# A change to a kernel

A Trainium2 kernel in raw Bass. Each change is traced through the code before it is run; then its result is given, and at the end why.

## The inputs

From the reference program:

~~~python
kernel_name = 'mk_adaln_attn_ffn_d1_seqx_r8_28af5c'
~~~

The reference program's inputs, by name, type and shape:

~~~text
x: float32 [16, 128, 128]
cond_1024: float32 [16, 128]
L0_cond_gate_w: float32 [384, 4]
L0_cond_gate_b: float32 [4]
L0_cond_time_w: float32 [128, 8]
L0_cond_time_b: float32 [8]
L0_cond_ew1: float32 [4, 128, 512]
L0_cond_eb1: float32 [4, 512]
L0_cond_ew2: float32 [4, 512, 128]
L0_cond_eb2: float32 [4, 128]
L0_cond_sw1: float32 [128, 512]
L0_cond_sb1: float32 [512]
L0_cond_sw2: float32 [512, 128]
L0_cond_sb2: float32 [128]
L0_attn_in_proj_w: float32 [772, 128]
L0_attn_conv_w: float32 [512, 4]
L0_attn_conv_b: float32 [512]
L0_attn_dt_bias: float32 [4]
L0_attn_A_log: float32 [4]
L0_attn_D: float32 [4]
L0_attn_norm_w: float32 [256]
L0_attn_out_proj_w: float32 [128, 256]
L0_cond2_weight_matrix: float32 [256, 128]
L0_cond2_W_proj: float32 [128, 128]
L0_cond2_b_proj: float32 [128]
L0_ffn_w1: float32 [512, 128]
L0_ffn_b1: float32 [512]
L0_ffn_w2: float32 [128, 512]
L0_ffn_b2: float32 [128]
~~~

## The kernel

This version passes the check below. Parts that the changes do not touch are left out, as marked.

~~~python
import concourse.bass as bass
from concourse import mybir
from contextlib import ExitStack
import math
class Order:
    def __init__(self, eng, sem):
        self.eng, self.sem, self.count = eng, sem, 0
    def step(self, ins):
        self.count += 1
        ins.then_inc(self.sem, 1)
        return self.count
    def wait(self, mark=None):
        self.eng.wait_ge(self.sem, self.count if mark is None else mark)
    def link(self, ins):
        self.step(ins)
        self.wait()
def build(nc, x, cond, gate_w, gate_b, time_w, time_b, ew1, eb1, ew2, eb2, sw1, sb1, sw2, sb2,
# ... lines 18 to 21 left out
    f16 = mybir.dt.float16
    ALU = mybir.AluOpType
    ACT = mybir.ActivationFunctionType
    AX = mybir.AxisListType
    P = 128
    B, L, DM = x.shape
    E = gate_w.shape[1]
    H = sw1.shape[1]
    HC = H // P
    DI = out_w.shape[1]
    JI = DI // P
    NH = dt_bias.shape[0]
    HD = DI // NH
# ... lines 35 to 39 left out
    GB = 4
    NG = B // GB
    GT = GB * L
    GP = GB // 2
    L3 = L // 3
    EPS = 1e-5
    MAGIC = 1.5 * 2.0 ** 23
    K = 2
    U = GB * K
    GR = GB * NH
    XS, WS, CS, IS = 8.0, 1024.0, 8.0, 64.0
    XC = JI
    ctx = ExitStack()
    with ctx:
        def sb(name, shape, dt=f32):
            return ctx.enter_context(nc.sbuf_tensor(name, shape, dt))
        def sem(name):
            return ctx.enter_context(nc.semaphore(name))
        bank = [ctx.enter_context(nc.psum_tensor(f"bank{i}", [P, 512], f32)) for i in range(8)]
        dA_dram = nc.dram_tensor("dA_dram", [NG - 1, GR * L], f32).ap()
        x_tok = sb("x_tok", [P, B, DM])
# ... lines 61 to 65 left out
        res = sb("res", [P, B, DM])
        up_nat = sb("up_nat", [P, E + 1, H])
# ... lines 68 to 74 stand in the diff
        b2_parts = sb("b2_parts", [NR, DM], f16)
        C_SB1 = 0
        C_CB = C_SB1 + HC
        C_PB = C_CB + JC
        C_NW = C_PB + 1
        C_COND = C_NW + JI
        C_END = C_COND + B
# ... lines 82 to 90 stand in the diff
        TAP0 = X0 + DI
        BC = CD - DI
        in_hi = sb("in_hi", [P, TAP0 + KW * BC], f16)
# ... lines 94 to 113 left out
        ident = sb("ident", [P, P])
        identb = sb("identb", [P, P], bf16)
        ident4 = sb("ident4", [P, NH, L])
# ... lines 117 to 150 stand in the diff
        hid_s = sb("hid_s", [P, 2, HC, GT])
        hid = sb("hid", [P, 4, HC * L])
# ... lines 153 to 159 left out
        xD = sb("xD", [P, JI, GT])
        xbc = sb("xbc", [P, JC, GT])
        g_sb = sb("g_sb", [P, GT])
# ... lines 163 to 168 stand in the diff
        r_grp = sb("r_grp", [P, GB, DM])
# ... lines 170 to 174 left out
        uw_rows = sb("uw_rows", [96, P], bf16)
# ... lines 176 to 197 left out
        h_sq = sb("h_sq", [P, F])
# ... lines 199 to 219 stand in the diff
        def col(c, n=1):
            return cols[:, c:c + n]
        IN_PARTS = ((slice(0, X0), bank[7][:, 0:X0]), (slice(X0, TAP0), bank[6][:, DI:2 * DI]),
# ... lines 223 to 235 left out
        def batches(p=None):
            return range(GB) if p is None else range(2 * p, 2 * p + 2)
# ... lines 238 to 241 left out
        def pair_cols(p):
            return slice(p * 2 * L, (p + 1) * 2 * L)
        block = ctx.enter_context(nc.Block())
        @block.sync
        def _(sp):
            for g in range(NG):
# ... lines 248 to 259 stand in the diff
                    sp.dma_start(dst, src).then_inc(s["bias_in"], 16)
            for dst, src in ((in_nat[:, :, :], in_w[0:6 * P, :].rearrange("(c p) d -> p c d", p=P)),
# ... lines 262 to 293 left out
            sp.wait_ge(s["out_sent"], 16 * (LAST + GP))
        @block.gpsimd
        def _(pool):
            order = Order(pool, s["p_order"])
            order.link(pool.memset(ident[:, :], 0.0))
            order.link(pool.affine_select(out=ident[:, :], in_=ident[:, :], compare_op=ALU.not_equal, fill=1.0,
                                          base=0, pattern=[[-1, P]], channel_multiplier=1))
            pool.sem_inc(s["ident_ready"], 1)
# ... lines 302 to 315 stand in the diff
            order.step(pool.affine_select(out=mask[:, 1:2], in_=mask[:, 1:2], compare_op=ALU.is_gt, fill=0.0,
# ... lines 317 to 334 stand in the diff
            pool.sem_inc(s["consts"], 1)
            def bias_weights(g):
                if g:
                    pool.wait_ge(s["down_s_done"], g)
                pool.tensor_tensor(w_mask_T[:, :, :],
                                   w_T[:, g * GB:(g + 1) * GB].unsqueeze(2).broadcast_to([NR, GB, L]),
                                   mask_T[:, :].unsqueeze(1).broadcast_to([NR, GB, L]), ALU.mult)\
                    .then_inc(s["w_mask_T_ready"], 1)
# ... lines 343 to 372 left out
            def add_b2(g):
                pool.wait_ge(s["r_grp_ready"], (g + 1) * GB)
                pool.tensor_tensor(res[:, g * GB:(g + 1) * GB, :], r_grp[:, :, :],
                                   b2_sb[:, :].unsqueeze(1).broadcast_to([P, GB, DM]), ALU.add)\
                    .then_inc(s["res_b2_ready"], 1)
            def quant_power(g, k, p=None):
                pool.wait_ge(s[f"ssq{k + 1}"], g * GB + batches(p).stop)
                order.link(pool.tensor_scalar(ms[:, g % 2, k, span(p)], ssq[:, g % 2, k, span(p)], EPS * (DM, F)[k], None,
# ... lines 381 to 392 stand in the diff
            for k in range(KW):
# ... lines 394 to 421 left out
        def _(act):
# ... lines 423 to 425 left out
            for src, c in small:
                act.dma_start(rows[c:c + src.shape[0], :], src).then_inc(s["rows_in"], 16)
# ... lines 428 to 459 stand in the diff
                    act.wait_ge(s["down_s_done"], g - 1)
                act.activation(hid_s[:, g % 2, c, :], shared_bank(g, c)[:, :], ACT.Gelu_apprx_tanh, bias=col(C_SB1 + c),
# ... lines 462 to 467 stand in the diff
                for c in range(HC):
                    at = slice(c * L, (c + 1) * L)
                    ins = act.activation(hid[:, u % 4, at], bank[u % 2][:, at], ACT.Gelu_apprx_tanh,
                                         bias=slot_bias[:, b, k, c:c + 1], scale=1.0 / (XS * WS))
                ins.then_inc(s["gelu_done"], 1)
            def copy_shared(g):
                act.wait_ge(s["down_s_done"], g + 1)
# ... lines 475 to 486 left out
            def magnitudes():
                act.wait_ge(s["ffn_in"], 64)
                act.activation(wabs[:, 0, :], w1_nat[:, :, :].rearrange("p c d -> p (c d)"), ACT.Abs,
                               accum_out=wsum[:, 0:1]).then_inc(s["abs_done"], 1)
# ... lines 491 to 552 left out
            def squares_1(g, p=None):
                act.wait_ge(s["e_ready"], done(g, p))
                for b in batches(p):
                    act.activation(e_sq[:, b * DM:(b + 1) * DM], e_grp[:, b, :], ACT.Square,
                                   accum_out=ssq[:, g % 2, 0, b:b + 1])\
# ... lines 558 to 570 left out
            def squares_2(g, b):
# ... lines 572 to 574 left out
                act.activation(h_sq[:, :], h_of(g)[:, b, :], ACT.Square,
                               accum_out=ssq[:, g % 2, 1, b:b + 1]).then_inc(s["ssq2"], 1)
            def copy_q2_T(g, b):
# ... lines 578 to 580 left out
                act.activation(q2_T[:, b, :], ffn_bank(g, b)[:, :], ACT.Copy, bias=-MAGIC).then_inc(s["q2T_ready"], 1)
            def condition():
                act.wait_ge(s["u_psum"], 1)
# ... lines 584 to 590 stand in the diff
            in_first(1)
# ... lines 592 to 689 left out
        def _(dve):
# ... lines 691 to 698 left out
            def x_second(g):
                dve.wait_ge(s["x_hi_ready"], g + 1)
                at = slice(g * GT, (g + 1) * GT)
                v.scalar_tensor_tensor(out=x_lo[:, at], in0=bank[X_BANK[g]][:, :], scalar=XS, in1=x_hi[:, at],
                                       op0=ALU.mult, op1=ALU.subtract).then_inc(s["x_lo_ready"], 1)
            def up_second(e):
                dve.wait_ge(s["up_hi_ready"], 1 if e == E else e + 2)
# ... lines 706 to 801 stand in the diff
                order.wait(w_slot_at)
                at = bank[2 + p][:, :].rearrange("q (b k d) -> q b k d", k=K, d=DM)
                first = []
                for k in range(K):
                    for b in range(2):
                        if k:
                            order.wait(first[b])
# ... lines 809 to 826 left out
            def out_weights():
# ... lines 828 to 830 left out
                for h in range(NH):
                    lo = h % 2 * HD
# ... lines 833 to 929 left out
            def gate_y(g, p):
                dve.wait_ge(s["z_ready"], (g + 1) * JI)
                dve.wait_ge(s["y_psum"], g * GB + 2 * p + 2)
                if g:
                    dve.wait_ge(s["out_proj_psum"], g)
                    dve.wait_ge(s["y_sq_ready"], g * GP)
                at = pair_cols(p)
                y = bank[4 + p][:, :].rearrange("q (j n) -> q j n", j=JI)
                if g < LAST:
                    dve.wait_ge(s["xD_ready"], g + 1)
# ... lines 940 to 945 stand in the diff
                v.tensor_scalar(y_ms[:, span(p)], src, 1.0 / DI, EPS, ALU.mult, ALU.add).then_inc(s["ms_ready"], 1)
            def add_residual(g, p=None):
                dve.wait_ge(s["out_proj_psum"], done(g, p))
                dve.wait_ge(s["yr_ready"], done(g, p))
# ... lines 950 to 1045 left out
            for g in range(NG):
# ... lines 1047 to 1082 left out
                gate_y(g, 1)
                if f >= 0:
# ... lines 1085 to 1091 stand in the diff
                    round_2(f, 1)
                    whole_2(f, 0)
# ... lines 1094 to 1175 left out
        def _(pe):
            mm, tr = pe.matmul, pe.transpose
            def transpose_tokens(g):
                pe.wait_ge(x_in[g], 16)
# ... lines 1180 to 1200 stand in the diff
                return mm(dst, w_lo, m_hi, start=False, stop=True)
            def shared_up(g, c):
                if c >= 2 and g:
                    pe.wait_ge(s["gelu_s_done"], g * HC + c - 1)
                elif g:
                    pe.wait_ge(s["gelu_done"], (g - 1) * U + U - 1 + c)
                elif c == 3:
                    pe.wait_ge(s["gelu_s_done"], 1)
                w = slice(E * H + c * P, E * H + (c + 1) * P)
# ... lines 1210 to 1230 stand in the diff
                elif g:
                    pe.wait_ge(s["z_ready"], (g - 1) * JI + u + 1)
                else:
                    pe.wait_ge(s["gelu_s_done"], (HC, 2)[u])
                at = slice(g * GT + u // K * L, g * GT + (u // K + 1) * L)
                for c in range(HC):
                    w = bass.ds(e_at[u] + c * P, P)
                    ins = three(bank[u % 2][:, c * L:(c + 1) * L], up_hi[:, w], up_lo[:, w],
                                x_hi[:, at], x_lo[:, at])
                ins.then_inc(s["up_done"], 1)
            def slot_down(g, u, e_at):
# ... lines 1242 to 1250 left out
                dst = bank[2 + p][:, u % 4 * DM:(u % 4 + 1) * DM]
# ... lines 1252 to 1340 left out
            def heads(g, b):
# ... lines 1342 to 1349 left out
                for h in range(NH):
                    lo = h % 2 * HD
# ... lines 1352 to 1356 left out
            def out_proj(g, p):
                pe.wait_ge(s["y_g_ready"], g * GP + p + 1)
                to = bank[p] if g == LAST else bank[4][:, pair_cols(p)]
                for b in range(2):
                    at = slice((2 * p + b) * L, (2 * p + b + 1) * L)
                    for j in range(JI):
                        ins = mm(to[:, b * DM:(b + 1) * DM], y_g[:, j, at], out_T[:, j, :],
                                 start=(j == 0), stop=(j == JI - 1))
                if p == GP - 1 or g == LAST:
                    ins.then_inc(s["out_proj_psum"], 1)
# ... lines 1367 to 1377 stand in the diff
                        for j in range(JI):
                            ins = mm(bank[p][:, 2 * DM + b % 2:2 * DM + b % 2 + 1], y_sq[:, j, b * L:(b + 1) * L],
                                     ones[:, 0:1], start=(j == 0), stop=(j == JI - 1))
                ins.then_inc(s["ss_psum"], 1)
            def transpose_r(g, p=None):
                pe.wait_ge(s["r_grp_ready"], g * GB + batches(p).stop)
# ... lines 1384 to 1447 left out
            def ffn_down(g, p=None):
# ... lines 1449 to 1452 left out
                for n, b in enumerate(batches(p)):
                    if p is not None:
                        pe.wait_ge(s["q2T_ready"], g * GB + b + 1)
                    for c in range(FC):
                        ins = mm(bank[7 if p is None else 6 + p][:, n * DM:(n + 1) * DM], q2_T[:, b, c * L:(c + 1) * L],
                                 w2_qT[:, c, :], start=(c == 0), stop=(c == FC - 1))
# ... lines 1459 to 1489 stand in the diff
                tr(bank[7][:, j * P:(j + 1) * P], in_nat[:, j, :], ident[:, :])
            tr(bank[7][:, DI:DI + NH], in_nat_dt[:, :], ident[0:NH, 0:NH]).then_inc(s["in_psum"], 1)
            for j in range(JI):
                tr(bank[6][:, j * P:(j + 1) * P], out_nat[:, j * P:(j + 1) * P], ident[:, :])
# ... lines 1494 to 1502 stand in the diff
            transpose_tap(0)
# ... lines 1504 to 1527 left out
            for g in range(NG):
# ... lines 1529 to 1550 left out
                e_at = slot_experts(e)
# ... lines 1552 to 1555 left out
                    ffn_up(f, 2)
# ... lines 1557 to 1564 stand in the diff
                    mm(bank[6][0:B, 0:P], u_T[:, :], mix_sb[:, 0, :], start=True, stop=True).then_inc(s["uw_psum"], 1)
                slot_up(e, 2, e_at)
# ... lines 1567 to 1574 left out
                slot_down(e, 2, e_at)
                slot_up(e, 5, e_at)
# ... lines 1577 to 1584 stand in the diff
                if f >= 0:
# ... lines 1586 to 1674 left out
~~~

## The check

Each version is built for the chip and then run in the instruction-level simulator with its race detector on. The run must end, and the outputs must be finite and agree with the reference within bounds. A version can fail by a data race, a semaphore race, a deadlock, NaN or inf, wrong values, a read of memory that it has not written, or a refusal by the build. The simulator fills memory that was never written with NaN and refuses most reads of bytes that still belong to an earlier tile.

## Change 1, to the kernel above

~~~diff
--- before.py
+++ after.py
@@ -68,7 +68,8 @@
         up_hi = sb("up_hi", [P, (E + 1) * H], f16)
         up_lo = sb("up_lo", [P, (E + 1) * H], f16)
         down = sb("down", [P, (E + 1) * HC * DM])
-        eb1_rows = sb("eb1_rows", [E, H])
+        eb1_rows = sb("eb1_rows", [E * HC, P])
+        eb1_cols = sb("eb1_cols", [P, E, HC])
         NR = 64 + E + 1
         b2_rows = sb("b2_rows", [NR, DM])
         b2_first = sb("b2_first", [NR, DM], f16)
@@ -82,9 +83,9 @@
         rows = sb("rows", [C_END, P])
         cols = sb("cols", [P, C_END])
         gate_w_sb = sb("gate_w_sb", [P, 3, E])
-        gate_b_sb = sb("gate_b_sb", [B, E])
+        gate_b_sb = sb("gate_b_sb", [P, E])
         time_w_sb = sb("time_w_sb", [P, 2 * E])
-        time_b_sb = sb("time_b_sb", [B, 2 * E])
+        time_b_sb = sb("time_b_sb", [P, 2 * E])
         in_nat = sb("in_nat", [P, 6, DM])
         in_nat_dt = sb("in_nat_dt", [NH, DM])
         X0 = DI + NH
@@ -117,34 +118,32 @@
         ones = sb("ones", [P, P])
         select = sb("select", [96, B], bf16)
         part = sb("part", [P, 1])
-        lower = sb("lower", [B, E, E])
-        number = sb("number", [B, 2, E])
+        below = sb("below", [P, E, E])
+        number = sb("number", [1, E])
         mask = sb("mask", [P, E + 1])
         mask_rows = sb("mask_rows", [P, NR])
         mask_T = sb("mask_T", [NR, P])
+        regions = sb("regions", [P, 3])
         minus_half = sb("minus_half", [P, GB])
-        thirds = sb("thirds", [P, B, 3])
-        agg = sb("agg", [P, 3, B])
         cond_silu = sb("cond_silu", [P, B])
-        mod = sb("mod", [B, 2 * E])
-        gl = sb("gl", [B, E])
-        gmax = sb("gmax", [B, 1])
-        gsum = sb("gsum", [B, 1])
-        prob = sb("prob", [B, E])
-        gt = sb("gt", [B, E, E])
-        eq = sb("eq", [B, E, E])
-        rank = sb("rank", [B, E])
-        pick = sb("pick", [B, K, E])
-        w_all = sb("w_all", [B, E + 1])
-        sent = sb("sent", [B, K * E + K])
-        spread = sb("spread", [B, B, K * E + K])
-        picked = sb("picked", [B, K, E])
-        w_tok = sb("w_tok", [P, B * K, E])
+        mod = sb("mod", [P, B, 2 * E])
+        gl = sb("gl", [P, B, E])
+        gmax = sb("gmax", [P, B])
+        prob = sb("prob", [P, B, E])
+        gsum = sb("gsum", [P, B])
+        gtop = sb("gtop", [P, B])
+        rank = sb("rank", [P, B, E])
+        numbers = sb("numbers", [1, B, K, E])
+        first_col = sb("first_col", [1, B * K])
+        offset = sb("offset", [1, B * K], mybir.dt.int32)
+        pick = sb("pick", [P, B, K, E])
+        w_all = sb("w_all", [P, B, E + 1])
+        w_tok = sb("w_tok", [P, B, E])
+        w_pick = sb("w_pick", [P, B, K, E])
         w_slot = sb("w_slot", [P, B, K])
-        offset = sb("offset", [1, B * K], mybir.dt.int32)
-        pick_T = sb("pick_T", [E, K, B])
-        w_first = sb("w_first", [B, E + 1], f16)
-        w_rows = sb("w_rows", [B, NR])
+        w_own = sb("w_own", [NR, B, E + 1])
+        w_row = sb("w_row", [NR, B])
+        w_first = sb("w_first", [NR, B], f16)
         w_T = sb("w_T", [NR, B])
         w_mask_T = sb("w_mask_T", [NR, GB, L], f16)
         slot_bias = sb("slot_bias", [P, B, K, HC])
@@ -163,6 +162,10 @@
         x_dt = sb("x_dt", [P, GB, DI])
         mixer = sb("mixer", [P, GB, NH * L])
         y_g = sb("y_g", [P, JI, GT])
+        time_prod = mixer[:, 0, 0:2 * E * B].rearrange("p (b n) -> p b n", n=2 * E)
+        gate_prod = mixer[:, 1, 0:3 * E * B].rearrange("p (j b e) -> p j b e", j=3, e=E)
+        gt = mixer[:, 2, 0:B * E * E].rearrange("p (b e n) -> p b e n", e=E, n=E)
+        bias_prod = mixer[:, 3, 0:GB * K * HC * E].rearrange("p (u c e) -> p u c e", c=HC, e=E)
         y_sq = sb("y_sq", [P, JI, GT])
         y_ms = sb("y_ms", [P, GB])
         y_r = sb("y_r", [P, GB])
@@ -199,21 +202,22 @@
         q2 = sb("q2", [P, GB, F], bf16)
         q2_T = sb("q2_T", [P, GB, F], bf16)
         y_out = sb("y_out", [P, GB, DM])
-        names = """proj_in shared_in experts_in down_s_in downs_in bias_in in_in ffn_in gate_in mix_in rows_in
+        names = """proj_in shared_in experts_in down_s_in downs_in bias_in in_in ffn_in gate_in mix_in rows_in eb1_in
             dA_out dA_in out_sent v_order p_order ident_ready consts
-            x_T_psum thirds_ready x_hi_ready x_lo_ready cols_psum cols_ready agg_ready silu_ready gate_psum gl_ready
-            prob_exp spread_ready sent_psum offset_ready sent_ready w_rows_ready gate_T_psum gate_T_ready slot_bias_psum slot_bias_ready
+            x_T_psum x_hi_ready x_lo_ready cols_psum cols_ready regions_ready regions_psum silu_ready time_prod_ready mod_psum
+            gate_prod_ready gate_psum gl_ready prob_exp offset_ready w_T_ready slot_bias_ready consts_psum
             w_mask_T_ready up_hi_ready up_lo_ready u_psum u_ready uw_psum uw_ready
             up_s_done gelu_s_done up_done gelu_done down_s_done down_done y_s_copied y_added res_ready
             c_T_psum c_hi_ready c_lo_ready dt_psum dt_in dt_exp dt_w dt_ln dt_mul dA_ready dA_T_psum dA_row_ready dA_psum D_diag_ready
             in_psum in_hi_ready in_ready in_tap_ready out_ready
             abs_done sum_psum wmean_ready w_q_ready w_qT_psum w_qT_ready
             xr_psum x_tap_ready x_conv_ready x_ready bc_psum bc_ready z_psum z_ready xD_ready xs_T_psum x_dt_ready g_psum g_copied scan_done mix_ready
-            y_psum y_g_ready y_sq_ready ss_psum ms_ready yr_ready out_proj_psum r_grp_ready res_b2_ready
+            y_psum y_g_ready y_sq_ready y_sum_ready ss_psum ms_ready yr_ready out_proj_psum r_grp_ready res_b2_ready
             rT_psum rT_ready e_psum e_ready ssq1 rr1 q1_ready q1T_psum q1T_ready h_psum h_pre_ready h_act_ready
             ssq2 rr2 q2_f_ready q2_ready q2T_psum q2T_ready o_psum y_out_ready""".split()
         s = {n: sem(n) for n in names}
         x_in = [sem(f"x_in{g}") for g in range(NG)]
+        MEANS, EB1, MOD, LOGIT, MASK = 64, 112, 128, 256, 320
         X_BANK = (7, 4, 5, 6)
         ROWS = 5
         LAST = NG - 1
@@ -248,12 +252,13 @@
                 sp.dma_start(x_tok[:, g * GB:(g + 1) * GB, :],
                              x[g * GB:(g + 1) * GB, :, :].rearrange("b t d -> t b d")).then_inc(x_in[g], 16)
             sp.dma_start(up_nat[:, E, :], sw1).then_inc(s["shared_in"], 16)
-            sp.dma_start(up_nat[:, 0:E, :], ew1.rearrange("e d h -> d e h")).then_inc(s["experts_in"], 16)
+            for lo in range(0, E, 2):
+                sp.dma_start(up_nat[:, lo:lo + 2, :], ew1[lo:lo + 2, :, :].rearrange("e d h -> d e h"))\
+                    .then_inc(s["experts_in"], 16)
             sp.dma_start(down[:, E * H:].rearrange("p (c d) -> p c d", d=DM),
                          sw2.rearrange("(c p) d -> p c d", p=P)).then_inc(s["down_s_in"], 16)
             sp.dma_start(down[:, 0:E * H].rearrange("p (c d) -> p c d", d=DM),
                          ew2.rearrange("e (c p) d -> p (e c) d", p=P)).then_inc(s["downs_in"], 16)
-            sp.dma_start(eb1_rows[:, :], eb1).then_inc(s["bias_in"], 16)
             for lo in (0, 32, 64):
                 for dst, src in ((b2_rows[lo:lo + E, :], eb2),
                                  (b2_rows[lo + E:lo + E + 1, :], sb2.rearrange("(c p) -> c p", p=P))):
@@ -302,14 +307,8 @@
             pool.dma_start(mix_sb[:, :, :], mix_w.rearrange("(k p) c -> p k c", p=P)).then_inc(s["mix_in"], 16)
             order.step(pool.memset(mask[:, :], 1.0))
             order.step(pool.memset(part[:, :], 1.0))
-            order.step(pool.memset(lower[:, :, :], 1.0))
+            order.step(pool.memset(regions[:, :], 1.0 / L))
             order.step(pool.memset(ones[:, :], 1.0))
-            order.step(pool.memset(minus_half[:, :], -0.5))
-            for e in range(E):
-                order.step(pool.memset(number[:, :, e:e + 1], float(e)))
-            order.step(pool.memset(w_all[:, :], 1.0))
-            for rows_of in (mask_rows, w_rows, b2_parts, select, uw_rows):
-                order.step(pool.memset(rows_of[:, :], 0.0))
             order.wait()
             order.step(pool.affine_select(out=part[:, :], in_=part[:, :], compare_op=ALU.is_ge, fill=0.0,
                                           base=-2 * L3, pattern=[[0, 1]], channel_multiplier=1))
@@ -317,18 +316,27 @@
                                           base=L3, pattern=[[0, 1]], channel_multiplier=-1))
             order.step(pool.affine_select(out=mask[:, 2:3], in_=mask[:, 2:3], compare_op=ALU.is_ge, fill=0.0,
                                           base=-L3, pattern=[[0, 1]], channel_multiplier=1))
-            order.step(pool.affine_select(out=lower[:, :, :], in_=lower[:, :, :], compare_op=ALU.is_gt, fill=0.0,
-                                          base=0, pattern=[[1, E], [-1, E]], channel_multiplier=0))
             order.wait()
             order.link(pool.tensor_tensor(mask[:, 1:2], mask[:, 1:2], part[:, :], ALU.add))
+            pool.tensor_scalar(regions[:, 1:3], mask[:, 1:3], 1.0 / (L - L3), None, ALU.mult)\
+                .then_inc(s["regions_ready"], 1)
+            pool.dma_start(eb1_rows[:, :], eb1.rearrange("e (c p) -> (e c) p", p=P)).then_inc(s["eb1_in"], 16)
+            order.step(pool.memset(below[:, :, :], -1e-37))
+            order.step(pool.memset(minus_half[:, :], -0.5))
+            for e in range(E):
+                order.step(pool.memset(number[:, e:e + 1], float(e * H)))
+            order.step(pool.memset(w_all[:, :, :], 1.0))
+            for rows_of in (mask_rows, b2_parts, select, uw_rows):
+                order.step(pool.memset(rows_of[:, :], 0.0))
+            order.wait()
+            order.step(pool.affine_select(out=below[:, :, :], in_=below[:, :, :], compare_op=ALU.is_gt, fill=0.0,
+                                          base=0, pattern=[[1, E], [-1, E]], channel_multiplier=0))
             for lo in (0, 32, 64):
                 order.step(pool.tensor_copy(mask_rows[:, lo:lo + E + 1], mask[:, :]))
-            order.wait()
+            for lo in (0, 32, 64):
+                order.link(pool.tensor_copy(select[lo:lo + B, :], ident[lo:lo + B, lo:lo + B]))
             pool.sem_inc(s["consts"], 1)
             order.step(pool.tensor_copy(identb[:, :], ident[:, :]))
-            order.wait()
-            for lo in (0, 32, 64):
-                order.link(pool.tensor_copy(select[lo:lo + B, :], ident[lo:lo + B, lo:lo + B]))
             for h in range(NH):
                 order.step(pool.tensor_copy(ident4[:, h, :], ident[:, :]))
             order.wait()
@@ -381,12 +389,12 @@
                                               ALU.add))
                 pool.tensor_tensor(rr[:, g % 2, k, span(p)], ms[:, g % 2, k, span(p)], minus_half[:, span(p)], ALU.pow)\
                     .then_inc(s[f"rr{k + 1}"], 1)
-            pool.wait_ge(s["bias_in"], 16 * 7)
+            pool.wait_ge(s["bias_in"], 16 * 6)
             for lo in (0, 32):
                 order.link(pool.tensor_copy(b2_parts[lo:lo + E + 1, :], b2_rows[lo:lo + E + 1, :]))
             order.link(pool.tensor_copy(b2_first[64:NR, :], b2_rows[64:NR, :]))
             order.link(pool.tensor_tensor(b2_parts[64:NR, :], b2_rows[64:NR, :], b2_first[64:NR, :], ALU.subtract))
-            pool.wait_ge(s["gate_T_ready"], 1)
+            pool.wait_ge(s["w_T_ready"], 1)
             bias_weights(0)
             pool.wait_ge(s["up_lo_ready"], E + 1)
             pool.wait_ge(s["in_in"], 16 * 7)
@@ -428,32 +436,30 @@
             assert len(small) == ROWS
             for dst, src in ((time_w_sb[:, :], time_w),
                              (gate_w_sb[:, :, :], gate_w.rearrange("(j p) e -> p j e", p=P)),
-                             (gate_b_sb[:, :], gate_b.partition_broadcast(B)),
-                             (time_b_sb[:, :], time_b.partition_broadcast(B))):
+                             (gate_b_sb[:, :], gate_b.partition_broadcast(P)),
+                             (time_b_sb[:, :], time_b.partition_broadcast(P))):
                 act.dma_start(dst, src).then_inc(s["gate_in"], 16)
             act.preload_act_table_set("silu_and_others")
             def x_first(g):
-                act.wait_ge(s["thirds_ready"], g + 1)
+                act.wait_ge(s["x_T_psum"], g + 1)
                 act.activation(x_hi[:, g * GT:(g + 1) * GT], bank[X_BANK[g]][:, :], ACT.Copy, scale=XS)\
                     .then_inc(s["x_hi_ready"], 1)
             def up_first(e):
                 act.activation(up_hi[:, e * H:(e + 1) * H], up_nat[:, e, :], ACT.Copy, scale=WS)\
                     .then_inc(s["up_hi_ready"], 1)
             x_first(0)
-            x_first(1)
             act.wait_ge(s["cols_ready"], 1)
             act.activation(cond_silu[:, :], col(C_COND, B), ACT.Silu).then_inc(s["silu_ready"], 1)
             act.preload_act_table_set("exp_and_others")
-            x_first(2)
             act.wait_ge(s["shared_in"], 16)
             up_first(E)
-            x_first(3)
             act.wait_ge(s["gl_ready"], 1)
-            act.activation(prob[:, :], gl[:, :], ACT.Exp, bias=gmax[:, 0:1], accum_out=gsum[:, 0:1])\
-                .then_inc(s["prob_exp"], 1)
-            act.wait_ge(s["experts_in"], 16)
+            act.activation(prob[:, :, :], gl[:, :, :], ACT.Exp).then_inc(s["prob_exp"], 1)
             for e in range(E):
+                act.wait_ge(s["experts_in"], 16 * (e // 2 + 1))
                 up_first(e)
+            for g in range(1, NG):
+                x_first(g)
             def shared_gelu(g, c):
                 act.wait_ge(s["up_s_done"], g * HC + c + 1)
                 if g >= 2:
@@ -462,6 +468,8 @@
                                scale=1.0 / (XS * WS)).then_inc(s["gelu_s_done"], 1)
             def slot_gelu(g, u):
                 act.wait_ge(s["up_done"], g * U + u + 1)
+                if u == 0:
+                    act.wait_ge(s["slot_bias_ready"], g + 1)
                 if g * U + u >= 4:
                     act.wait_ge(s["down_done"], g * U + u - 3)
                 b, k = g * GB + u // K, u % K
@@ -584,7 +592,6 @@
                 act.activation(u_T[:, :], bank[6][:, 0:B], ACT.Gelu, bias=col(C_PB)).then_inc(s["u_ready"], 1)
             for c in range(HC):
                 shared_gelu(0, c)
-            act.wait_ge(s["slot_bias_ready"], 1)
             slot_gelu(0, 0)
             in_first(0)
             slot_gelu(0, 1)
@@ -706,96 +713,90 @@
                 v.scalar_tensor_tensor(out=up_lo[:, e * H:(e + 1) * H], in0=up_nat[:, e, :], scalar=WS,
                                        in1=up_hi[:, e * H:(e + 1) * H], op0=ALU.mult, op1=ALU.subtract)\
                     .then_inc(s["up_lo_ready"], 1)
-            def sum_thirds(g):
-                dve.wait_ge(s["x_T_psum"], g + 1)
-                tokens = bank[X_BANK[g]][:, :].rearrange("p (b t) -> p b t", t=L)
-                order.step(v.tensor_reduce(thirds[:, g * GB:(g + 1) * GB, 0:2],
-                                           tokens[:, :, 0:2 * L3].rearrange("p b (r t) -> p b r t", t=L3), AX.X, ALU.add))
-                v.tensor_reduce(thirds[:, g * GB:(g + 1) * GB, 2:3], tokens[:, :, 2 * L3:], AX.X, ALU.add)\
-                    .then_inc(s["thirds_ready"], 1)
-            sum_thirds(0)
-            sum_thirds(1)
             dve.wait_ge(s["cols_psum"], 1)
             v.tensor_copy(cols[:, :], bank[3][:, 0:C_END]).then_inc(s["cols_ready"], 1)
             x_second(0)
-            sum_thirds(2)
-            sum_thirds(3)
-            dve.wait_ge(s["thirds_ready"], NG)
+            dve.wait_ge(s["gate_in"], 64)
+            dve.wait_ge(s["silu_ready"], 1)
+            v.tensor_tensor(time_prod[:, :, :], cond_silu[:, :].unsqueeze(2).broadcast_to([P, B, 2 * E]),
+                            time_w_sb[:, :].unsqueeze(1).broadcast_to([P, B, 2 * E]), ALU.mult)\
+                .then_inc(s["time_prod_ready"], 1)
+            dve.wait_ge(s["regions_psum"], NG)
+            v.tensor_tensor(gate_prod[:, :, :, :],
+                            bank[3][:, MEANS:MEANS + 3 * B].rearrange("p (b j) -> p j b", j=3).unsqueeze(3)
+                            .broadcast_to([P, 3, B, E]),
+                            gate_w_sb[:, :, :].unsqueeze(2).broadcast_to([P, 3, B, E]), ALU.mult)\
+                .then_inc(s["gate_prod_ready"], 1)
+            dve.wait_ge(s["mod_psum"], 1)
+            link(v.scalar_tensor_tensor(out=mod[:, :, :], in0=bank[3][:, MOD:MOD + 2 * E * B].rearrange("p (b n) -> p b n", n=2 * E),
+                                        scalar=0.0, in1=time_b_sb[:, :].unsqueeze(1).broadcast_to([P, B, 2 * E]),
+                                        op0=ALU.add, op1=ALU.add))
+            link(v.tensor_scalar(mod[:, :, 0:E], mod[:, :, 0:E], 1.0, None, ALU.add))
+            link(v.tensor_tensor(gl[:, :, :], mod[:, :, 0:E], gate_b_sb[:, :].unsqueeze(1).broadcast_to([P, B, E]), ALU.mult))
+            link(v.tensor_tensor(mod[:, :, E:], mod[:, :, E:], gl[:, :, :], ALU.add))
+            dve.wait_ge(s["gate_psum"], 1)
+            link(v.tensor_tensor(gl[:, :, :], bank[3][:, LOGIT:LOGIT + E * B].rearrange("p (b e) -> p b e", e=E),
+                                 mod[:, :, 0:E], ALU.mult))
+            link(v.tensor_tensor(gl[:, :, :], gl[:, :, :], mod[:, :, E:], ALU.add))
+            link(v.tensor_reduce(gmax[:, :], gl[:, :, :], AX.X, ALU.max))
+            v.tensor_tensor(gl[:, :, :], gl[:, :, :], gmax[:, :].unsqueeze(2).broadcast_to([P, B, E]), ALU.subtract)\
+                .then_inc(s["gl_ready"], 1)
+            up_second(E)
+            dve.wait_ge(s["prob_exp"], 1)
+            link(v.tensor_tensor(gt[:, :, :, :], prob[:, :, :].unsqueeze(2).broadcast_to([P, B, E, E]),
+                                 prob[:, :, :].unsqueeze(3).broadcast_to([P, B, E, E]), ALU.subtract))
+            dve.wait_ge(s["consts"], 1)
+            link(v.tensor_tensor(gt[:, :, :, :], gt[:, :, :, :], below[:, :, :].unsqueeze(1).broadcast_to([P, B, E, E]), ALU.is_gt))
+            link(v.tensor_reduce(rank[:, :, :], gt[:, :, :, :], AX.X, ALU.add))
+            for k in range(K):
+                order.step(v.scalar_tensor_tensor(out=numbers[:, :, k, :], in0=rank[0:1, :, :], scalar=float(k),
+                                                  in1=number[:, :].unsqueeze(1).broadcast_to([1, B, E]),
+                                                  op0=ALU.is_equal, op1=ALU.mult))
             order.wait()
-            order.step(v.tensor_tensor(agg[:, 1, :], thirds[:, :, 0], thirds[:, :, 2], ALU.add))
-            link(v.tensor_tensor(agg[:, 2, :], thirds[:, :, 1], thirds[:, :, 2], ALU.add))
-            link(v.tensor_tensor(agg[:, 0, :], agg[:, 2, :], thirds[:, :, 0], ALU.add))
-            order.step(v.tensor_scalar(agg[:, 0, :], agg[:, 0, :], 1.0 / L, None, ALU.mult))
-            link(v.tensor_scalar(agg[:, 1:3, :], agg[:, 1:3, :], 1.0 / (L - L3), None, ALU.mult))
-            dve.sem_inc(s["agg_ready"], 1)
-            up_second(E)
-            dve.wait_ge(s["gate_in"], 64)
-            dve.wait_ge(s["gate_psum"], 1)
-            order.step(v.tensor_tensor(mod[:, :], bank[3][0:B, 64:64 + 2 * E], time_b_sb[:, :], ALU.add))
-            link(v.tensor_tensor(gl[:, :], bank[3][0:B, 96:96 + E], gate_b_sb[:, :], ALU.add))
-            link(v.scalar_tensor_tensor(out=gl[:, :], in0=mod[:, 0:E], scalar=1.0, in1=gl[:, :],
-                                        op0=ALU.add, op1=ALU.mult))
-            link(v.tensor_tensor(gl[:, :], gl[:, :], mod[:, E:2 * E], ALU.add))
-            v.tensor_reduce(gmax[:, :], gl[:, :], AX.X, ALU.max, negate=True).then_inc(s["gl_ready"], 1)
-            dve.wait_ge(s["prob_exp"], 1)
-            link(v.reciprocal(gsum[:, :], gsum[:, :]))
-            link(v.tensor_scalar(prob[:, :], prob[:, :], gsum[:, 0:1], None, ALU.mult))
-            mine = prob[:, :].unsqueeze(2).broadcast_to([B, E, E])
-            other = prob[:, :].unsqueeze(1).broadcast_to([B, E, E])
-            dve.wait_ge(s["consts"], 1)
-            order.step(v.tensor_tensor(gt[:, :, :], other, mine, ALU.is_gt))
-            link(v.tensor_tensor(eq[:, :, :], other, mine, ALU.is_equal))
-            link(v.tensor_tensor(eq[:, :, :], eq[:, :, :], lower[:, :, :], ALU.mult))
-            link(v.tensor_tensor(gt[:, :, :], gt[:, :, :], eq[:, :, :], ALU.add))
-            link(v.tensor_reduce(rank[:, :], gt[:, :, :], AX.X, ALU.add))
-            link(v.scalar_tensor_tensor(out=w_all[:, 0:E], in0=rank[:, :], scalar=float(K), in1=prob[:, :],
-                                        op0=ALU.is_lt, op1=ALU.mult))
-            link(v.tensor_reduce(gsum[:, :], w_all[:, 0:E], AX.X, ALU.add))
-            link(v.tensor_scalar(gsum[:, :], gsum[:, :], 1e-8, None, ALU.add))
-            link(v.reciprocal(gsum[:, :], gsum[:, :]))
-            order.step(v.tensor_scalar(w_all[:, 0:E], w_all[:, 0:E], gsum[:, 0:1], None, ALU.mult))
+            link(v.tensor_reduce(first_col[:, :], numbers[:, :, :, :].rearrange("p b k e -> p (b k) e"), AX.X, ALU.add))
+            v.tensor_scalar(offset[:, :], first_col[:, :], float((E - 1) * H), None, ALU.min).then_inc(s["offset_ready"], 1)
+            up_second(0)
+            dve.wait_ge(s["consts_psum"], 1)
+            order.step(v.tensor_copy(eb1_cols[:, :, :].rearrange("p e c -> p (e c)"), bank[3][:, EB1:EB1 + E * HC]))
+            order.step(v.tensor_copy(mask_T[:, :], bank[3][0:NR, MASK:MASK + P]))
+            up_second(1)
             for k in range(K):
-                order.step(v.tensor_scalar(pick[:, k, :], rank[:, :], float(k), None, ALU.is_equal))
+                order.step(v.tensor_scalar(pick[:, :, k, :], rank[:, :, :], float(k), None, ALU.is_equal))
             order.wait()
-            order.step(v.tensor_tensor(sent[:, 0:K * E].rearrange("b (k e) -> b k e", e=E), pick[:, :, :],
-                                       w_all[:, 0:E].unsqueeze(1).broadcast_to([B, K, E]), ALU.mult))
-            link(v.tensor_tensor(picked[:, :, :], pick[:, :, :], number[:, :, :], ALU.mult))
-            link(v.tensor_reduce(sent[:, K * E:], picked[:, :, :], AX.X, ALU.add))
-            link(v.tensor_scalar(sent[:, K * E:], sent[:, K * E:], float(E - 1), float(H), ALU.min, ALU.mult))
-            v.tensor_tensor(spread[:, :, :], sent[:, :].unsqueeze(1).broadcast_to([B, B, K * E + K]),
-                            ident[0:B, 0:B].unsqueeze(2).broadcast_to([B, B, K * E + K]), ALU.mult)\
-                .then_inc(s["spread_ready"], 1)
-            link(v.tensor_copy(w_first[:, :], w_all[:, :]))
-            for lo in (0, 64):
-                order.step(v.tensor_copy(w_rows[:, lo:lo + E + 1], w_first[:, :]))
-            v.tensor_tensor(w_rows[:, 32:32 + E + 1], w_all[:, :], w_first[:, :], ALU.subtract)\
-                .then_inc(s["w_rows_ready"], 1)
-            up_second(0)
-            dve.wait_ge(s["sent_psum"], 1)
-            got = bank[3][:, 0:B * (K * E + K)].rearrange("p (b n) -> p b n", n=K * E + K)
-            v.tensor_copy(offset[:, :].rearrange("p (b k) -> p b k", k=K), got[0:1, :, K * E:])\
-                .then_inc(s["offset_ready"], 1)
-            for e in range(1, E):
-                up_second(e)
-            dve.wait_ge(s["gate_T_psum"], 1)
-            order.step(v.tensor_copy(pick_T[:, :, :].rearrange("e k b -> e (k b)"), bank[7][0:E, 0:K * B]))
-            order.step(v.tensor_copy(w_T[:, :], bank[7][0:NR, 64:64 + B]))
-            order.step(v.tensor_copy(mask_T[:, :], bank[7][0:NR, 128:256]))
+            up_second(2)
+            def slot_biases(g):
+                at = slice(g * GB, (g + 1) * GB)
+                link(v.tensor_tensor(bias_prod[:, :, :, :],
+                                     pick[:, at, :, :].rearrange("p b k e -> p (b k) e").unsqueeze(2).broadcast_to([P, GB * K, HC, E]),
+                                     eb1_cols[:, :, :].rearrange("p e c -> p c e").unsqueeze(1).broadcast_to([P, GB * K, HC, E]),
+                                     ALU.mult))
+                link(v.tensor_reduce(slot_bias[:, at, :, :].rearrange("p b k c -> p (b k) c"), bias_prod[:, :, :, :], AX.X, ALU.add))
+                dve.sem_inc(s["slot_bias_ready"], 1)
+            slot_biases(0)
+            up_second(3)
+            order.step(v.scalar_tensor_tensor(out=w_all[:, :, 0:E], in0=rank[:, :, :], scalar=float(K), in1=prob[:, :, :],
+                                              op0=ALU.is_lt, op1=ALU.mult))
+            link(v.tensor_reduce(gsum[:, :], prob[:, :, :], AX.X, ALU.add))
+            link(v.tensor_reduce(gtop[:, :], w_all[:, :, 0:E], AX.X, ALU.add))
+            link(v.scalar_tensor_tensor(out=gtop[:, :], in0=gsum[:, :], scalar=1e-8, in1=gtop[:, :], op0=ALU.mult, op1=ALU.add))
+            link(v.reciprocal(gtop[:, :], gtop[:, :]))
+            link(v.tensor_tensor(w_all[:, :, 0:E], w_all[:, :, 0:E], gtop[:, :].unsqueeze(2).broadcast_to([P, B, E]), ALU.mult))
+            link(v.tensor_tensor(w_own[:, :, :], w_all[0:NR, :, :], select[0:NR, 0:E + 1].unsqueeze(1).broadcast_to([NR, B, E + 1]),
+                                 ALU.mult))
+            link(v.tensor_reduce(w_row[:, :], w_own[:, :, :], AX.X, ALU.add))
+            link(v.tensor_copy(w_first[:, :], w_row[:, :]))
+            order.step(v.tensor_copy(w_T[:, :], w_first[:, :]))
             order.wait()
-            dve.sem_inc(s["gate_T_ready"], 1)
-            for k in range(K):
-                order.step(v.tensor_tensor(w_tok[:, :, :].rearrange("p (b k) e -> p b k e", k=K)[:, :, k, :],
-                                           got[:, :, k * E:(k + 1) * E],
-                                           mask[:, 0:E].unsqueeze(1).broadcast_to([P, B, E]), ALU.mult))
-            order.wait()
-            dve.sem_inc(s["sent_ready"], 1)
+            link(v.tensor_tensor(w_T[32:64, :], w_row[32:64, :], w_first[32:64, :], ALU.subtract))
+            dve.sem_inc(s["w_T_ready"], 1)
+            link(v.tensor_tensor(w_tok[:, :, :], w_all[:, :, 0:E], mask[:, 0:E].unsqueeze(1).broadcast_to([P, B, E]), ALU.mult))
+            link(v.tensor_tensor(w_pick[:, :, :, :], pick[:, :, :, :], w_tok[:, :, :].unsqueeze(2).broadcast_to([P, B, K, E]),
+                                 ALU.mult))
+            w_slot_at = order.step(v.tensor_reduce(w_slot[:, :, :].rearrange("p b k -> p (b k)"),
+                                                   w_pick[:, :, :, :].rearrange("p b k e -> p (b k) e"), AX.X, ALU.add))
             for g in range(1, NG):
                 x_second(g)
-            w_slot_at = order.step(v.tensor_reduce(w_slot[:, :, :].rearrange("p b k -> p (b k)"), w_tok[:, :, :], AX.X, ALU.add))
-            dve.wait_ge(s["slot_bias_psum"], 1)
-            v.tensor_copy(slot_bias[:, :, :, :].rearrange("p b k c -> p c k b"),
-                          bank[3][:, 0:HC * K * B].rearrange("p (c k b) -> p c k b", k=K, b=B))\
-                .then_inc(s["slot_bias_ready"], 1)
+                slot_biases(g)
             def add_slots(g, p):
                 dve.wait_ge(s["y_s_copied"], g + 1)
                 dve.wait_ge(s["down_done"], g * U + 4 * p + 4)
@@ -940,6 +941,10 @@
                     link(v.tensor_tensor(y_g[:, :, at], y, xD[:, :, at], ALU.add))
                     y = y_g[:, :, at]
                 v.tensor_tensor(y_g[:, :, at], y, z_act[:, :, at], ALU.mult).then_inc(s["y_g_ready"], 1)
+            def sum_halves(g, p):
+                dve.wait_ge(s["y_sq_ready"], g * GP + p + 1)
+                at = pair_cols(p)
+                v.tensor_tensor(y_sq[:, 0, at], y_sq[:, 0, at], y_sq[:, 1, at], ALU.add).then_inc(s["y_sum_ready"], 1)
             def mean_square(g, p=None):
                 dve.wait_ge(s["ss_psum"], done(g, p))
                 src = bank[5][:, 0:GB] if p is None else bank[p][:, 2 * DM:2 * DM + 2]
@@ -1085,7 +1090,9 @@
                     largest_2(f, 2)
                     largest_2(f, 3)
                     inverses(f, 1)
+                sum_halves(g, 0)
                 add_slots(e, 0)
+                sum_halves(g, 1)
                 if f >= 0:
                     scales_in(f, 1)
                     round_2(f, 0)
@@ -1180,21 +1187,36 @@
                 for b in range(GB):
                     ins = tr(bank[X_BANK[g]][:, b * L:(b + 1) * L], x_tok[:, g * GB + b, :], ident[:, :])
                 ins.then_inc(s["x_T_psum"], 1)
+            def sum_regions(g):
+                pe.wait_ge(x_in[g], 16)
+                pe.wait_ge(s["regions_ready"], 1)
+                for b in range(GB):
+                    at = MEANS + 3 * (g * GB + b)
+                    ins = mm(bank[3][:, at:at + 3], x_tok[:, g * GB + b, :], regions[:, :], start=True, stop=True)
+                ins.then_inc(s["regions_psum"], 1)
             pe.wait_ge(s["ident_ready"], 1)
             transpose_tokens(0)
-            transpose_tokens(1)
             pe.wait_ge(s["rows_in"], 16 * ROWS)
             tr(bank[3][:, 0:C_END], rows[:, :], ident[0:C_END, 0:C_END]).then_inc(s["cols_psum"], 1)
+            sum_regions(0)
+            sum_regions(1)
+            sum_regions(2)
+            sum_regions(3)
+            transpose_tokens(1)
+            pe.wait_ge(s["time_prod_ready"], 1)
+            mm(bank[3][:, MOD:MOD + 2 * E * B], ones[:, :], time_prod[:, :, :].rearrange("p b n -> p (b n)"),
+               start=True, stop=True).then_inc(s["mod_psum"], 1)
+            pe.wait_ge(s["gate_prod_ready"], 1)
+            for j in range(3):
+                ins = mm(bank[3][:, LOGIT:LOGIT + E * B], ones[:, :], gate_prod[:, j, :, :].rearrange("p b e -> p (b e)"),
+                         start=(j == 0), stop=(j == 2))
+            ins.then_inc(s["gate_psum"], 1)
+            pe.wait_ge(s["eb1_in"], 16)
+            pe.wait_ge(s["consts"], 1)
+            tr(bank[3][:, EB1:EB1 + E * HC], eb1_rows[:, :], ident[0:E * HC, 0:E * HC])
+            tr(bank[3][0:NR, MASK:MASK + P], mask_rows[:, :], ident[:, :]).then_inc(s["consts_psum"], 1)
             transpose_tokens(2)
             transpose_tokens(3)
-            pe.wait_ge(s["cols_ready"], 1)
-            pe.wait_ge(s["silu_ready"], 1)
-            pe.wait_ge(s["gate_in"], 64)
-            mm(bank[3][0:B, 64:64 + 2 * E], cond_silu[:, :], time_w_sb[:, :], start=True, stop=True)
-            pe.wait_ge(s["agg_ready"], 1)
-            for j in range(3):
-                ins = mm(bank[3][0:B, 96:96 + E], agg[:, j, :], gate_w_sb[:, j, :], start=(j == 0), stop=(j == 2))
-            ins.then_inc(s["gate_psum"], 1)
             def three(dst, w_hi, w_lo, m_hi, m_lo):
                 mm(dst, w_hi, m_hi, start=True, stop=False)
                 mm(dst, w_hi, m_lo, start=False, stop=False)
@@ -1210,21 +1232,20 @@
                 at = slice(g * GT, (g + 1) * GT)
                 three(shared_bank(g, c)[:, :], up_hi[:, w], up_lo[:, w], x_hi[:, at], x_lo[:, at])\
                     .then_inc(s["up_s_done"], 1)
-            def shared_down(g, p):
+            def shared_down(g):
                 pe.wait_ge(s["gelu_s_done"], (g + 1) * HC)
-                pe.wait_ge(s["w_mask_T_ready"], g + 1)
                 if g:
                     pe.wait_ge(s["dA_row_ready"], g)
                 else:
                     pe.wait_ge(s["slot_bias_ready"], 1)
-                for b in batches(p):
-                    dst = bank[3][:, b * DM:(b + 1) * DM]
-                    mm(dst, w_mask_T[:, b, :], b2_parts[:, :], start=True, stop=False)
+                for b in range(GB):
                     for c in range(HC):
-                        ins = mm(dst, hid_s[:, g % 2, c, b * L:(b + 1) * L], down[:, E * H + c * DM:E * H + (c + 1) * DM],
-                                 start=False, stop=(c == HC - 1))
-                if p == GP - 1:
-                    ins.then_inc(s["down_s_done"], 1)
+                        mm(bank[3][:, b * DM:(b + 1) * DM], hid_s[:, g % 2, c, b * L:(b + 1) * L],
+                           down[:, E * H + c * DM:E * H + (c + 1) * DM], start=(b + c == 0), stop=False)
+                pe.wait_ge(s["w_mask_T_ready"], g + 1)
+                for b in range(GB):
+                    ins = mm(bank[3][:, b * DM:(b + 1) * DM], w_mask_T[:, b, :], b2_parts[:, :], start=False, stop=(b == GB - 1))
+                ins.then_inc(s["down_s_done"], 1)
             def slot_up(g, u, e_at):
                 if u >= 2:
                     pe.wait_ge(s["gelu_done"], g * U + u - 1)
@@ -1367,11 +1388,10 @@
             def sum_squares(g, p=None):
                 if p is None:
                     pe.wait_ge(s["y_g_ready"], (g + 1) * GP)
-                    pe.wait_ge(s["y_sq_ready"], (g + 1) * GP)
+                    pe.wait_ge(s["y_sum_ready"], (g + 1) * GP)
                     for b in range(GB):
-                        for j in range(JI):
-                            ins = mm(bank[5][:, b:b + 1], y_sq[:, j, b * L:(b + 1) * L], ones[:, 0:1],
-                                     start=(j == 0), stop=(j == JI - 1))
+                        ins = mm(bank[5][:, b:b + 1], y_sq[:, 0, b * L:(b + 1) * L], ones[:, 0:1],
+                                 start=True, stop=True)
                 else:
                     pe.wait_ge(s["y_sq_ready"], g * GP + p + 1)
                     for b in batches(p):
@@ -1459,31 +1479,15 @@
                 ins.then_inc(s["o_psum"], 1)
             pe.wait_ge(s["x_lo_ready"], 1)
             pe.wait_ge(s["up_lo_ready"], 1)
-            for c in range(3):
+            for c in range(HC):
                 shared_up(0, c)
-            pe.wait_ge(s["spread_ready"], 1)
-            mm(bank[3][:, 0:B * (K * E + K)], ones[0:B, :], spread[:, :, :].rearrange("k b e -> k (b e)"),
-               start=True, stop=True).then_inc(s["sent_psum"], 1)
-            shared_up(0, 3)
-            pe.wait_ge(s["w_rows_ready"], 1)
-            pe.wait_ge(s["x_lo_ready"], 1)
-            pe.wait_ge(s["consts"], 1)
-            for k in range(K):
-                tr(bank[7][0:E, k * B:(k + 1) * B], pick[:, k, :], ident[0:B, 0:B])
-            tr(bank[7][0:NR, 64:64 + B], w_rows[:, :], ident[0:B, 0:B])
-            tr(bank[7][0:NR, 128:256], mask_rows[:, :], ident[:, :]).then_inc(s["gate_T_psum"], 1)
             pe.wait_ge(s["offset_ready"], 1)
             e_at = slot_experts(0)
             pe.wait_ge(s["up_lo_ready"], E + 1)
             slot_up(0, 0, e_at)
             slot_up(0, 1, e_at)
-            pe.wait_ge(s["gate_T_ready"], 1)
-            pe.wait_ge(s["sent_ready"], 1)
-            pe.wait_ge(s["bias_in"], 16 * 7)
-            for c in range(HC):
-                ins = mm(bank[3][:, c * K * B:(c + 1) * K * B], eb1_rows[:, c * P:(c + 1) * P],
-                         pick_T[:, :, :].rearrange("e k b -> e (k b)"), start=True, stop=True)
-            ins.then_inc(s["slot_bias_psum"], 1)
+            pe.wait_ge(s["down_s_in"], 16)
+            shared_down(0)
             pe.wait_ge(s["in_in"], 16 * 7)
             pe.wait_ge(s["x_lo_ready"], NG)
             for j in range(JI):
@@ -1494,9 +1498,6 @@
             for j in range(XC):
                 ins = tr(bank[6][:, DI + j * P:DI + (j + 1) * P], in_nat[:, JI + j, :], ident[:, :])
             ins.then_inc(s["in_psum"], 1)
-            pe.wait_ge(s["down_s_in"], 16)
-            shared_down(0, 0)
-            shared_down(0, 1)
             pe.wait_ge(s["downs_in"], 16)
             slot_up(0, 2, e_at)
             slot_down(0, 0, e_at)
@@ -1557,8 +1558,7 @@
                 transpose_x(g, 1)
                 if f >= 0:
                     ffn_up(f, 3)
-                shared_down(e, 0)
-                shared_down(e, 1)
+                shared_down(e)
                 if f < 0:
                     pe.wait_ge(s["u_ready"], 1)
                     pe.wait_ge(s["mix_in"], 16)
@@ -1577,8 +1577,8 @@
                 slot_down(e, 3, e_at)
                 out_proj(g, 0)
                 out_proj(g, 1)
+                slot_up(e, 6, e_at)
                 sum_squares(g)
-                slot_up(e, 6, e_at)
                 slot_down(e, 4, e_at)
                 slot_up(e, 7, e_at)
                 slot_down(e, 5, e_at)
~~~

### Trace

1. Hunks in order.
 - Buffers: `eb1_rows` becomes `[E * HC, P]`, `eb1_cols` is new, the gate biases spread to P partitions, and gating tensors are replicated over P.
 - Aliases: `time_prod`, `gate_prod`, `gt`, `bias_prod` are views of `mixer`.
 - Names: `eb1_in`, `regions_*`, `time_prod_ready`, `mod_psum`, `gate_prod_ready`, `w_T_ready`, `consts_psum`, `y_sum_ready`; bank 3 offsets 64, 112, 128, 256, 320.
 - SP: the expert load is split into pairs on `experts_in`, and the eb1 load moves to Pool.
 - Pool: `regions`, `below`, `number`, select copies, `bias_in` 16*6.
 - ACT: `x_first` waits `x_T_psum`, Exp has no bias, and `experts_in` is waited on in steps.
 - DVE: the whole router, `slot_biases`, `sum_halves`.
 - PE: `sum_regions`, ones-matmuls, one `shared_down`, `sum_squares` on one half.

2. Sizes. `X_BANK` has four entries, so NG = 4 and B = 16. MOD..LOGIT is 128 columns = 2*E*16, so E = 4. EB1..MOD is 16 = E*HC, so HC = 4. LOGIT..MASK is 64 = E*B, and MASK+128 = 448, below 512. The regions fit bank 3. The `mixer` views need 128, 192, 256 and 128 columns of a row of NH*L, so they fit for NH of 2 or more.

3. Expert load. The loop `for lo in range(0, E, 2)` runs for lo = 0 and lo = 2. Both DMAs do `.then_inc(s["experts_in"], 16)`, and SP has no wait between them. ACT runs `act.wait_ge(s["experts_in"], 16 * (e // 2 + 1))`: 16 for e = 0 and 1, then 32 for e = 2 and 3. Can the value 16 arise without DMA 0 having landed? Each DMA contributes up to sixteen increments from engines that finish separately. The Trainium skill's DMA page says that two DMAs in flight on one semaphore let the later one's increments fill the earlier one's count, and that completion is not FIFO per issuing engine. The total of 32 arrives only if both finish; the 16 can be, for instance, 9 from DMA 0 and 7 from DMA 1.

4. Does anything else close that wait? ACT stands behind `gl_ready` first, and `gl_ready` depends on `x_in`, `gate_in`, `rows_in` and `regions_ready`, none of which orders the expert DMAs. The read `up_first(0)` of `up_nat[:, 0, :]` has only this wait. Before the change the semaphore had one DMA and a wait of 16, which was its total. The multi-DMA waits on `gate_in` (64 for four), `rows_in` (16*ROWS) and `bias_in` ask for totals, and the x loads have one semaphore per group. So this wait can be met by different increments on every schedule.

5. `bias_in`: three `lo` times two DMAs gives 6, and Pool waits 16*6. PE's old 16*7 wait is removed. The count agrees.

6. Pool constants. `regions[:, 1:3]` reads mask after `order.link` of the add, and mask column 2 was covered by `order.wait()`. Column 1 is t < L3 or t >= 2*L3, column 2 is t >= L3; each covers L - L3 tokens. The select copies are links, so `consts` follows `below`, `mask_rows` and `select`. `eb1_in` has one DMA and is waited at 16. This closes.

7. Router. `gt` holds prob[n] - prob[e], compared with `below`, which is -1e-37 where n < e. Ties therefore count lower indices, as `lower` did. `offset` sums k-hits times e*H and is capped at (E-1)*H. The weight is p/(sum_top + 1e-8*sum_all), the same as the normalised form. `w_own` keeps rows 0-4, 32-36 and 64-68 through the identity blocks of `select`. `w_T[32:64]` becomes the residual, which pairs with `b2_parts` as `w_rows` did. Rows outside are 0 in the columns read, by the identity blocks' own zeros or because `select` was memset. No wrong value here.

8. Bank 3 between PE and DVE. PE increments `cols_psum` and goes straight to `sum_regions(0)`, whose waits are `x_in[g]` and `regions_ready`. DVE meanwhile runs `v.tensor_copy(cols[:, :], bank[3][:, 0:C_END])`. The removed line `pe.wait_ge(s["cols_ready"], 1)` used to hold bank 3. The columns are disjoint (under 64 against 64 and up), so no bytes conflict, but the bank and quadrants are the same. The PSUM page says any TensorE write beside a VectorE access to one bank and quadrant collides, whatever the columns.

9. The same shape recurs. `gate_prod` reads MEANS while the `time_prod` matmul, gated only by `time_prod_ready`, may write MOD. `mod` is read after `mod_psum` while the logit matmul runs behind `gate_prod_ready`. The logits are read while the `eb1_rows` and `mask_rows` transposes write. These overlaps depend on timing; whether each occurs is possible rather than certain.

10. Accumulation in `shared_down`. `start=(b + c == 0)` clears bank 3's bits once. b = 0, c = 1 adds; b = 1, c = 0 finds its columns clear and overwrites; the `w_mask_T` matmuls then add, and the last has stop. One clear precedes all, so the sums stand. For g = 0 the wait on `slot_bias_ready` 1 follows DVE's copies of EB1 and MASK out of bank 3.

11. Deadlock. DVE needs `regions_psum` 4; PE needs `x_in` and `regions_ready`. PE then needs `time_prod_ready`, which needs `silu_ready`, which needs `cols_ready`. `up_second(3)` needs `up_hi_ready` 5, which ACT gives before `x_first(1..3)`. `x_first` needs `transpose_tokens`, which come after `gate_psum` and `consts`. `shared_down(0)` needs `w_mask_T_ready`, then `w_T_ready`, which DVE reaches without later PE work. No cycle.

12. `slot_bias_ready` rises once per group by `sem_inc` after a link, and ACT waits g + 1 at u = 0. `bias_prod` rewrites are separated by links. Other writers of `mixer` are left out and stay open.

13. `sum_halves` adds half 1 into half 0 after `y_sq_ready`, and PE waits `y_sum_ready` before reading half 0. PE's move of `slot_up(e, 6)` ahead of `sum_squares` uses bank 0, not 5. The loop's last-group branch and the next `y_sq` writer are not printed.

14. Weighing. The partial wait of 16 on `experts_in` against two unordered DMAs is ambiguous on every schedule. The bank 3 overlaps are on disjoint columns and depend on timing, so they rank second. Values and ordering elsewhere hold. The forecast is a semaphore race at ACT's wait before `up_first(0)`.

Verdict before the run: it fails with a semaphore race (chance of passing: 20 in 100).

### Result

The version failed with a data race.

~~~text
PsumBankConflict: PSUM bank conflict (core 0): DVE READ(bank3) and the earlier PE WRITE(bank3) both use PSUM bank 3, partitions 0-31, and nothing orders them: the earlier instruction is PE instruction #15 and engine DVE is only synchronized with PE instructions through #5.
Prior Instruction I-1851 :  PE Matmult out=[dt.float32@bank3_set+91:[[512, 128], [1, 3]]] in=[dt.float32@regions_set:[[3, 128], [1, 3]], dt.float32@x_tok_set+1152:[[2048, 128], [1, 128]]] start_tensor_calc=True stop_tensor_calc=True tile_size=(128, 128) tile_position=(0, 0) 
Current Instruction I-902 : DVE TensorCopy wait:S[cols_psum]>=1 out=[dt.float32@cols_set:[[27, 128], [1, 27]]] in=[dt.float32@bank3_set:[[512, 128], [1, 27]]]  update:S[cols_ready]++1
~~~

## Trying a fix

Step 8 found it: I-902 reads columns 0-26 while I-1851, `sum_regions(2)` at 64+3*9=91, writes bank 3; nothing orders the two, since DVE is synchronized with PE only through #5 and the write is PE #15. PE must wait `cols_ready`. Step 9's places need order too, and step 3's pairs need separate semaphores.

~~~diff
--- before.py
+++ after.py
@@ -203,5 +203,5 @@
         q2_T = sb("q2_T", [P, GB, F], bf16)
         y_out = sb("y_out", [P, GB, DM])
-        names = """proj_in shared_in experts_in down_s_in downs_in bias_in in_in ffn_in gate_in mix_in rows_in eb1_in
+        names = """proj_in shared_in down_s_in downs_in bias_in in_in ffn_in gate_in mix_in rows_in eb1_in
             dA_out dA_in out_sent v_order p_order ident_ready consts
             x_T_psum x_hi_ready x_lo_ready cols_psum cols_ready regions_ready regions_psum silu_ready time_prod_ready mod_psum
@@ -218,4 +218,5 @@
         s = {n: sem(n) for n in names}
         x_in = [sem(f"x_in{g}") for g in range(NG)]
+        experts_in = [sem(f"experts_in{i}") for i in range((E + 1) // 2)]
         MEANS, EB1, MOD, LOGIT, MASK = 64, 112, 128, 256, 320
         X_BANK = (7, 4, 5, 6)
@@ -255,5 +256,5 @@
             for lo in range(0, E, 2):
                 sp.dma_start(up_nat[:, lo:lo + 2, :], ew1[lo:lo + 2, :, :].rearrange("e d h -> d e h"))\
-                    .then_inc(s["experts_in"], 16)
+                    .then_inc(experts_in[lo // 2], 16)
             sp.dma_start(down[:, E * H:].rearrange("p (c d) -> p c d", d=DM),
                          sw2.rearrange("(c p) d -> p c d", p=P)).then_inc(s["down_s_in"], 16)
@@ -457,5 +458,5 @@
             act.activation(prob[:, :, :], gl[:, :, :], ACT.Exp).then_inc(s["prob_exp"], 1)
             for e in range(E):
-                act.wait_ge(s["experts_in"], 16 * (e // 2 + 1))
+                act.wait_ge(experts_in[e // 2], 16)
                 up_first(e)
             for g in range(1, NG):
@@ -723,4 +724,8 @@
                 .then_inc(s["time_prod_ready"], 1)
             dve.wait_ge(s["regions_psum"], NG)
+            dve.wait_ge(s["mod_psum"], 1)
+            link(v.scalar_tensor_tensor(out=mod[:, :, :], in0=bank[3][:, MOD:MOD + 2 * E * B].rearrange("p (b n) -> p b n", n=2 * E),
+                                        scalar=0.0, in1=time_b_sb[:, :].unsqueeze(1).broadcast_to([P, B, 2 * E]),
+                                        op0=ALU.add, op1=ALU.add))
             v.tensor_tensor(gate_prod[:, :, :, :],
                             bank[3][:, MEANS:MEANS + 3 * B].rearrange("p (b j) -> p j b", j=3).unsqueeze(3)
@@ -728,8 +733,4 @@
                             gate_w_sb[:, :, :].unsqueeze(2).broadcast_to([P, 3, B, E]), ALU.mult)\
                 .then_inc(s["gate_prod_ready"], 1)
-            dve.wait_ge(s["mod_psum"], 1)
-            link(v.scalar_tensor_tensor(out=mod[:, :, :], in0=bank[3][:, MOD:MOD + 2 * E * B].rearrange("p (b n) -> p b n", n=2 * E),
-                                        scalar=0.0, in1=time_b_sb[:, :].unsqueeze(1).broadcast_to([P, B, 2 * E]),
-                                        op0=ALU.add, op1=ALU.add))
             link(v.tensor_scalar(mod[:, :, 0:E], mod[:, :, 0:E], 1.0, None, ALU.add))
             link(v.tensor_tensor(gl[:, :, :], mod[:, :, 0:E], gate_b_sb[:, :].unsqueeze(1).broadcast_to([P, B, E]), ALU.mult))
@@ -1199,4 +1200,5 @@
             pe.wait_ge(s["rows_in"], 16 * ROWS)
             tr(bank[3][:, 0:C_END], rows[:, :], ident[0:C_END, 0:C_END]).then_inc(s["cols_psum"], 1)
+            pe.wait_ge(s["cols_ready"], 1)
             sum_regions(0)
             sum_regions(1)
@@ -1212,4 +1214,5 @@
                          start=(j == 0), stop=(j == 2))
             ins.then_inc(s["gate_psum"], 1)
+            pe.wait_ge(s["gl_ready"], 1)
             pe.wait_ge(s["eb1_in"], 16)
             pe.wait_ge(s["consts"], 1)
~~~

Bank 3 now alternates. `cols_ready` frees it for the means and `mod_psum` ends those writes. Both reads finish before `gate_prod_ready` admits the logits, and `gl_ready` follows the logit read before the transposes. Each expert wait counts one DMA in full. The added waits close no cycle in the printed code. The main risk is a hidden conflict, most likely in left-out writers of `mixer`, whose views now carry router products. Chance of passing: 72 in 100.

The patched version passed the check.

The pass confirms that the reported pair is cured with the rest in place; it was not run on a chip. No run tested the step 9 waits, the `mod` reorder or the `experts_in` split alone, so "need separate semaphores" rests on the DMA rule. Given up: the region sums' overlap with the cols copy. The `gl_ready` wait also holds `transpose_tokens(2)` and `(3)`, and reaches past the logit read. Naming left-out `mixer` writers was a guess.

## Why change 1 failed

The deciding rule is the one in the Trainium skill's PSUM page: two engines on one bank and quadrant need an order between them, disjoint columns or not. In the earlier kernel `pe.wait_ge(s["cols_ready"], 1)` stood before PE's next bank 3 matmul; the change deleted it.

A chip would be exposed too: by that page, overlapping accesses raise `PSUM_COLLISION` and mostly give the reader wrong data. Whether they overlap on a given chip run is timing.

The trace in hindsight. Step 8 reached the exact pair, yet step 14 ranked it below `experts_in` because "the bank 3 overlaps are on disjoint columns and depend on timing". Step 8's own rule ignores columns, and the printed waits show no edge from the DVE read to the PE write, so the pair is unordered on every schedule. Step 9's pairs are unordered likewise; no run reported them.

Steps 3 and 4 described a real ambiguity: the second load's increments are ordered neither after the wait for 16 nor after the increments that it counts. The first run stopped at the bank 3 pair, so it neither confirms nor refutes a semaphore race there; the mistake was to rank it above that pair. The patched version removes the ambiguity by giving each load its own semaphore, with `experts_in = [sem(f"experts_in{i}") for i in range((E + 1) // 2)]`.

Step 11 is wrong on order: `transpose_tokens(1)` stands before the `time_prod_ready` wait, not after `gate_psum` and `consts`. Its finding of no cycle survives.

To carry over. When a change puts more PE results into a PSUM bank or drops a PE wait on another engine's access, check that each access of that bank by another engine is ordered, one way or the other, against every PE write in the same bank and quadrant, disjoint columns included, and do not discount an unordered pair as mere timing.
